# A change to a kernel

A Trainium2 kernel in raw Bass. Each change is traced through the code before it is run; then its result is given, and at the end why.

## The inputs

From the reference program:

~~~python
kernel_name = 'mk_decoder_preln_d1_seqx_r8_6a9439'
~~~

The reference program's inputs, by name, type and shape:

~~~text
x: float32 [4, 256, 128]
ctx_1024: float32 [4, 64, 128]
L0_attn_w_qkv: float32 [128, 384]
L0_attn_ln_w: float32 [128]
L0_attn_w_proj: float32 [128, 128]
L0_xattn_ln_gamma: float32 [128]
L0_xattn_ln_beta: float32 [128]
L0_xattn_w_q: float32 [128, 1024]
L0_xattn_w_kv: float32 [128, 2048]
L0_xattn_w_out: float32 [1024, 128]
L0_xattn_b_out: float32 [128]
L0_xattn_gate: float32 [1]
L0_ffn_router_w: float32 [16, 128]
L0_ffn_bias: float32 [16]
L0_ffn_gate_w: float32 [16, 128, 128]
L0_ffn_up_w: float32 [16, 128, 128]
L0_ffn_down_w: float32 [16, 128, 128]
L0_ffn_sh_gate_w: float32 [128, 256]
L0_ffn_sh_up_w: float32 [128, 256]
L0_ffn_sh_down_w: float32 [256, 128]
~~~

## The kernel

This version passes the check below. Parts that the changes do not touch are left out, as marked.

~~~python
from contextlib import ExitStack
import concourse.bass as bass
from concourse import mybir
F32 = mybir.dt.float32
F32R = mybir.dt.float32r
ALU = mybir.AluOpType
ACT = mybir.ActivationFunctionType
AX = mybir.AxisListType
P = 128
QUAD = 32
def decoder_layer(
    nc: bass.Bass,
    x_in: bass.AP,
    ctx_in: bass.AP,
    w_qkv: bass.AP,
    ln_w: bass.AP,
    w_proj: bass.AP,
    gamma: bass.AP,
    beta: bass.AP,
    w_q: bass.AP,
    w_kv: bass.AP,
    w_out: bass.AP,
# ... lines 23 to 33 left out
):
    B, T, D = x_in.shape
    NT = B * T // P
    TPB = T // P
    LS = 32
    HD = 8
    H1 = D // HD
    NR = 4
    NG = P // LS
    HR = H1 // NR
    VA = HR * (HD + 1)
    CTX = ctx_in.shape[1]
    INNER = w_q.shape[1]
    DH = 64
    H2 = INNER // DH
    NPAIR = H2 // 2
    E, _, F = gate_w.shape
    NSH = sh_gate_w.shape[1] // F
    NE = E + NSH
    NGRP = 4
    EPG = E // NGRP
    TOPK = 4
    CHUNK = 512
    NCH = B * T // CHUNK
    TPC = CHUNK // P
    RING = 4
    SPREAD = 8
    LN_EPS = 1e-5
    RMS_EPS = 1e-6
    NEG = -3.0e38
    assert D == P and F == P and CTX == 64 and HR == 4 and NR * QUAD == P and LS == QUAD
    with ExitStack() as ctx:
        def sb(name, shape, dt=F32):
            return ctx.enter_context(nc.sbuf_tensor(name, shape, dt))
        def sem(name):
            return ctx.enter_context(nc.semaphore(name))
        wide = ctx.enter_context(nc.psum_tensor("banks", [P, 8, 512], F32))
# ... lines 71 to 91 left out
        act_hi = sb("act_hi", [P, 3, CHUNK], F32R)
        act_lo = sb("act_lo", [P, 3, CHUNK], F32R)
# ... lines 94 to 179 left out
        stored = sem("stored")
        zeroed = sem("zeroed")
        vbd_zero = sem("vbd_zeroed")
        late_r = sem("late_constants")
# ... lines 184 to 231 left out
        sub2_s = sem("sub2")
        p2_s = sem("exp2")
        sum2_s = sem("sum2")
        rs2_s = sem("rs2")
# ... lines 236 to 238 left out
        o2_s = sem("out2")
        res2_s = sem("residual2")
        wsplit_hi = sem("w_hi")
        wsplit_lo = sem("w_lo")
        x3T_s = sem("x3T_copied")
        x3hi_s = sem("x3hi")
        x3lo_s = sem("x3lo")
        lg_s = sem("logits")
        eneg_s = sem("exp_logits")
        route = sem("route_step")
# ... lines 249 to 258 left out
        scale_s = sem("act_scaled")
        ahi_s = sem("act_hi")
        alo_s = sem("act_lo")
# ... lines 262 to 265 left out
        XA = [bank[n] for n in (0, 1, 6, 7)]
        XB = [bank[n] for n in (2, 3, 4, 5)]
        PV, P1T = bank[4], bank[5]
        FOLD = 6
# ... lines 270 to 273 left out
        YTCOL, PROJCOL = NR * VA, NR * VA + P
        DOWN_SPLITS = {0: (0, 1), 1: (2, 3), 2: (4, 5), 3: (6,), 4: (7,), 5: (8,)}
        UNITS = [("sh", 0, 0), ("sh", 1, 0), ("ex", 0, 0), ("sh", 0, 1), ("sh", 1, 1)]
        UNITS += [("ex", e, 0) for e in range(1, RING)] + [("ex", e, 1) for e in range(RING)]
        UNITS += [("ex", e, c) for e in range(RING, E) for c in range(NCH)]
        NK = len(UNITS)
        NS = NK - NCH
        ROUTED = [k for k in range(NS) if UNITS[k][0] == "ex"]
        def chunk(k):
            return UNITS[k][2]
        def weight_no(k):
            kind, e, c = UNITS[k]
            return e if kind == "sh" else NSH + e
        def uses_over(n):
            return max(k for k in range(NK) if weight_no(k) == n) + 1
        def act_of(k):
            return act[:, k % 8, :] if k % 8 < 4 else act_more[:, k % 8 - 4, :]
        def units_of_chunk(c):
            return [k for k in range(NS) if chunk(k) == c]
        SUM = [bank[5], bank[6]]
        SUMT = [bank[7], bank[4]]
        LAST_BANKS = ((0, 0, 1, 1), (2, 3, 5, 6))
# ... lines 296 to 311 left out
        STEPS = 2 * NT + 3
# ... lines 313 to 322 left out
        def copies_before(u, banks=None):
            n = unit_no[u]
            return max([m + 1 for m in range(n) if fold_banks(units[m]) & (banks or fold_banks(u))], default=0)
        def units_of(i, part):
            return units_at[i][part] if i in units_at else []
# ... lines 328 to 359 left out
            def load_next(n):
                sp.wait_ge(wsplit_lo, n - RING + 1)
                load_expert(n - NSH, n % RING)
# ... lines 363 to 393 left out
        def _(pool):
# ... lines 395 to 401 left out
            def norm_apply(n, t, dst):
# ... lines 403 to 406 left out
                pool.tensor_scalar(dst, x[:, t, :], nmean[:, n, t, :], rstd[:, n, t, :],
                                   ALU.add, ALU.mult).then_inc(xn_s[n], 1)
            pool.memset(zero_col[:, :], 0.0).then_inc(zeroed, 1)
            pool.memset(half[:, :], -0.5).then_inc(zeroed, 1)
            pool.memset(ident[:, :], 0.0).then_inc(zeroed, 1)
            pool.memset(causal4[:, :, :], 0.0).then_inc(zeroed, 1)
            pool.memset(headsel[:, :], 1.0).then_inc(zeroed, 1)
            pool.memset(keep[:, :, :], 1.0).then_inc(zeroed, 1)
            pool.wait_ge(zeroed, 6)
            pool.affine_select(out=ident[:, :], in_=ident[:, :], compare_op=ALU.not_equal, fill=1.0, base=0,
                               pattern=[[-1, P]], channel_multiplier=1).then_inc(ident_r, 1)
# ... lines 418 to 448 left out
            def late_constants():
                pool.memset(keep[:, :, 0:1], 0.0).then_inc(late_r, 1)
# ... lines 451 to 491 left out
            late_constants()
            for i in range(STEPS):
                if 2 <= i < NT + 2:
                    norm_scale(1, i - 2, 1.0 + LN_EPS, LN_EPS * LN_EPS)
# ... lines 496 to 511 left out
            def split_next(n):
                pool.wait_ge(u_s, uses_over(n - RING))
                split_weights(n, n % RING, n // RING)
# ... lines 515 to 529 left out
        def _(sc):
            def copy_xnT(p):
                sc.wait_ge(xT_s[0], p + 1)
                sc.copy(xnT[:, p, :], XA[p][:, 0:2 * P]).then_inc(xnT_s, 1)
# ... lines 534 to 538 left out
            def copy_q(p):
                sc.copy(q_raw[:, p, :, :], XB[p].rearrange("p (a n d) -> p a n d", a=2, n=2)[:, :, 0, :]).then_inc(q_s, 1)
            def copy_qT(p):
                sc.wait_ge(qTp_s, p + 1)
                sc.copy(qT[:, p, :], XA[p][:, 0:2 * P]).then_inc(qT_s, 1)
# ... lines 544 to 552 left out
            def gate_tanh():
                sc.wait_ge(rowb_l, 32)
                sc.activation(tgate[:, :], rowb[:, E:E + 1], ACT.Tanh).then_inc(tg_r, 1)
# ... lines 556 to 566 left out
            def copy_yT(t):
                sc.wait_ge(yTp_s, t + 1)
                if t >= 2:
                    sc.wait_ge(o1_s, t - 1)
                sc.copy(yT[:, t % 2, :], PV[:, YTCOL:YTCOL + P]).then_inc(yT_s, 1)
            def copy_fold(u, part=None):
                kind, j = u
                if part == 1 and kind not in ("A", "VW"):
                    return
                sc.wait_ge(f_ready, unit_no[u] + 1)
                if kind == "ctx":
                    sc.copy(ctxT[:, :, :].rearrange("p b s -> p (b s)"), bank[7][:, 0:B * CTX]).then_inc(f_copied, 1)
                elif kind == "wq":
                    sc.activation(wqT[:, :, :].rearrange("p j d -> p (j d)"),
                                  wide[:, 4:6, :].rearrange("p n s -> p (n s)"), ACT.Copy,
                                  scale=float(DH) ** -0.5).then_inc(f_copied, 1)
                elif kind == "kv":
                    sc.copy(kv_sb[:, j, :, :].rearrange("p m s -> p (m s)"),
                            bank[min(fold_banks(u))]).then_inc(f_copied, 1)
                elif kind == "A":
                    for n in range(2):
                        if n == part or part is None:
                            sc.copy(qk_fold[:, :, 4 * j + 2 * n:4 * j + 2 * n + 2, :].rearrange("p b n s -> p n b s"),
                                    bank[FOLD + n].rearrange("p (n b s) -> p n b s", n=2, b=B)
                                    ).then_inc(f_copied if n else half_s, 1)
                elif kind == "x2":
                    if j == 0:
                        sc.wait_ge(small_l, 32)
                    sc.activation(xn2T[:, j, :], T1[:, XN2COL:XN2COL + 2 * P], ACT.Identity, scale=gamma_col[:, :],
                                  bias=beta_col[:, :]).then_inc(f_copied, 1)
                elif kind == "rw":
                    sc.copy(rwT[:, :], T1[:, RWCOL:RWCOL + E]).then_inc(f_copied, 1)
                else:
                    if j == 0:
                        sc.wait_ge(tg_r, 1)
                        sc.wait_ge(dsplit_lo, NE // 2)
                    for n in range(2):
                        if n == part or part is None:
                            sc.activation(vo_fold[:, 2 * j + n, :, :].rearrange("p b d -> p (b d)"), bank[FOLD + n], ACT.Copy,
                                          scale=tgate[:, :]).then_inc(f_copied if n else half_s, 1)
            def exp2(t):
                p = p2[:, t % 4, :, :].rearrange("p h k -> p (h k)")
                sc.wait_ge(sub2_s, t + 1)
                sc.activation(p, p, ACT.Exp).then_inc(p2_s, 1)
            def copy_p2T(t):
                for n in range(2):
                    sc.wait_ge(p2T_s, 2 * t + n + 1)
                    if t >= 1:
                        sc.wait_ge(o2_s, t)
                    sc.copy(p2T[:, 4 * n:4 * n + 4, :].rearrange("p j q -> p (j q)"), PT2[n]).then_inc(p2Tc_s, 1)
            def silu(k):
                sc.wait_ge(h_s, k + 1)
                if k >= 2:
                    sc.wait_ge(g_s, k - 1)
                sc.activation(sil[:, k % 2, :], bank[2 * (k % 2)], ACT.Silu).then_inc(sil_s, 1)
            def round_act(k):
                if k in ROUTED:
                    sc.wait_ge(scale_s, ROUTED.index(k) + 1)
                else:
                    sc.wait_ge(g_s, k + 1)
                if k >= 3:
                    sc.wait_ge(y_s, k - 2)
                sc.copy(act_hi[:, k % 3, :], act_of(k)).then_inc(ahi_s, 1)
            def copy_combT(c):
                sc.wait_ge(combTp_s, c + 1)
                sc.copy(combT[:, c * CHUNK:(c + 1) * CHUNK], bank[4][0:E, :]).then_inc(combT_s, 1)
            def copy_sum(c):
                sc.wait_ge(y_s, units_of_chunk(c)[-1] + 1)
                sc.copy(ysum[:, c, :], SUM[c]).then_inc(ysum_s, 1)
            def copy_x3T(t):
                sc.wait_ge(xT_s[2], t + 1)
                if t >= 2:
                    sc.wait_ge(x3lo_s, t - 1)
                    sc.wait_ge(lg_s, t - 1)
                sc.copy(x3T[:, t % 2, :], T1[:, X3COL:X3COL + P]).then_inc(x3T_s, 1)
                sc.wait_ge(x3T_s, t + 1)
                sc.copy(x3hi[:, t * P:(t + 1) * P], x3T[:, t % 2, :]).then_inc(x3hi_s, 1)
            early, late = slice(0, TPC), slice(TPC, NT)
            def exp_logits(ts):
                sc.wait_ge(lg_s, ts.stop)
                sc.activation(eneg[:, ts, :].rearrange("p t e -> p (t e)"), T1[:, LGCOL + ts.start * E:LGCOL + ts.stop * E],
                              ACT.Exp, scale=-1.0).then_inc(eneg_s, 1)
            sc.dma_start(x[:, 1, :], x_in.rearrange("b (n p) d -> b p n d", p=P)[0][:, 1, :]).then_inc(x_in_s[0], 16)
            sc.dma_start(lnw_col[:, :], ln_w.rearrange("(p o) -> p o", o=1)).then_inc(lnw_l, 16)
            sc.wait_ge(zeroed, 1)
            sc.copy(vbd[:, NT // 2:NT, :, :, :, :].rearrange("p t g r h d -> p (t g r h d)"),
                    zero_col[:, 0:1].to_broadcast([P, NT // 2 * NG * NR * VA])).then_inc(vbd_zero, 1)
            copy_xnT(0)
            square(0)
            copy_xnT(1)
            copy_fold(("ctx", 0))
            copy_q(0)
            square(1)
            copy_qT(0)
            copy_xnT(2)
            copy_q(1)
            copy_fold(("wq", 0))
            copy_v(0)
            square(2)
            copy_q(2)
            copy_qT(1)
            copy_fold(("kv", 0))
            copy_xnT(3)
            copy_v(1)
            square(3)
            copy_q(3)
            copy_qT(2)
            copy_fold(("kv", 1))
            copy_qT(3)
            copy_v(2)
            copy_v(3)
            for i in range(NT):
                if i >= 1:
                    copy_p1T(i - 1)
                for u in units_of(i, 0):
                    copy_fold(u)
                exp1(i)
                for u in units_of(i, 1):
                    copy_fold(u, 0)
                if i >= 1:
                    copy_yT(i - 1)
                for u in units_of(i, 1):
                    copy_fold(u, 1)
                if i == 2:
                    gate_tanh()
            copy_p1T(NT - 1)
            for u in units_of(NT, 0):
                copy_fold(u)
            exp2(0)
            for u in units_of(NT, 1):
                copy_fold(u, 0)
            copy_yT(NT - 1)
            for u in units_of(NT, 1):
                copy_fold(u, 1)
            for i in range(NT + 1, STEPS):
                for u in units_of(i, 0):
                    copy_fold(u)
                if NT + 2 <= i < 2 * NT + 2:
                    copy_p2T(i - NT - 2)
                if i == 2 * NT + 2:
                    round_act(0)
                    round_act(1)
                if NT + 3 <= i:
                    copy_x3T(i - NT - 3)
                if i < 2 * NT:
                    exp2(i - NT)
                if i == 2 * NT - 2:
                    exp_logits(early)
                if i == 2 * NT + 1:
                    silu(0)
                    silu(1)
            exp_logits(late)
            silu(2)
            silu(3)
            copy_combT(0)
            silu(4)
            for k in range(5, 10):
                silu(k)
                round_act(k - 3)
            copy_combT(1)
            silu(10)
            round_act(7)
            silu(11)
            silu(12)
            round_act(8)
            round_act(9)
            silu(13)
            round_act(10)
            round_act(11)
            silu(14)
            round_act(12)
            round_act(13)
            for k in range(15, NK):
                silu(k)
                if k - 1 < NS:
                    round_act(k - 1)
            copy_sum(0)
            copy_sum(1)
            ot = out.rearrange("b (n p) d -> (b n) p d", p=P)
            for t in range(1, NT, 2):
                sc.wait_ge(acc_s, t // TPC + 2 + t)
                sc.dma_start(ot[t], x[:, t, :]).then_inc(stored, 16)
        @block.vector
        def _(dve):
            def norm_stats(n, t):
                dve.wait_ge((res1_s, res2_s)[n - 1], t + 1)
                dve.bn_stats(stats[:, n, t % 2, :], x[:, t, :]).then_inc(bn_s[n], 1)
                dve.wait_ge(bn_s[n], t + 1)
                dve.bn_aggr(mv[:, n, t, :], stats[:, n, t % 2, :]).then_inc(mv_s[n], 1)
            def norm_stats_pair(p):
                dve.wait_ge(x_in_s[p], 32 if p == 0 else 16)
                for t in (2 * p, 2 * p + 1):
                    dve.bn_stats(stats1[:, t, :], x[:, t, :]).then_inc(bn_s[0], 1)
                for t in (2 * p, 2 * p + 1):
                    dve.wait_ge(bn_s[0], t + 1)
                    dve.bn_aggr(mv[:, 0, t, :], stats1[:, t, :]).then_inc(mv_s[0], 1)
            def norm_apply_pair(p):
                dve.wait_ge(rstd_s[0], p + 1)
                for t in (2 * p, 2 * p + 1):
                    dve.tensor_scalar(xn1[:, t, :], x[:, t, :], mv[:, 0, t, 0:1], rstd[:, 0, t, :],
                                      ALU.subtract, ALU.mult).then_inc(xn_s[0], 1)
            def sum_squares(p):
                dve.wait_ge(sq_s, p + 1)
                dve.tensor_reduce(ss[:, p, :], sq[:, p % 2, :, :, :].rearrange("p a n d -> p (a n) d"), AX.X,
                                  ALU.add).then_inc(ss_s, 1)
            def head_mask():
                dve.wait_ge(headsel_r, 2)
                dve.tensor_reduce(hmask[:, :], headsel[:, :].rearrange("p (r h) -> p h r", r=NR), AX.X,
                                  ALU.add).then_inc(hm_r, 1)
                dve.wait_ge(lnw_l, 16)
                dve.wait_ge(hm_r, 1)
                dve.tensor_scalar(hmask[:, :], hmask[:, :], float(HD) ** -0.5, lnw_col[:, :],
                                  ALU.mult, ALU.mult).then_inc(hm_r, 1)
                dve.wait_ge(hm_r, 2)
                dve.tensor_scalar(hmask[:, :], hmask[:, :], lnw_col[:, :], None, ALU.mult).then_inc(hm_r, 1)
            def normalize_k(p):
                dve.wait_ge(rqk_s, p + 1)
                dve.wait_ge(q_s, p + 1)
                dve.tensor_tensor(kn[:, p, :, :], XB[p].rearrange("p (a n d) -> p a n d", a=2, n=2)[:, :, 1, :],
                                  rqk[:, p, :, 1:2].to_broadcast([P, 2, D]), ALU.mult).then_inc(kn_s, 1)
            def build_kbd(p):
                dve.wait_ge(kTp_s, p + 1)
                if p == 0:
                    dve.wait_ge(hm_r, 3)
                for a in range(2):
                    dve.tensor_tensor(kbd[:, 2 * p + a, :, :, :],
                                      XB[p][:, a * P:(a + 1) * P].rearrange("p (g k) -> p g k", g=NG).unsqueeze(2)
                                      .to_broadcast([P, NG, HR, LS]),
                                      hmask[:, :].unsqueeze(1).unsqueeze(3).to_broadcast([P, NG, HR, LS]),
                                      ALU.mult).then_inc(kbd_s, 1)
            def mask1(t):
                dve.wait_ge(S1_s, t + 1)
                if t == 0:
                    dve.wait_ge(const_r, NG)
                if t >= 2:
                    dve.wait_ge(p1_s, t - 1)
                dve.scalar_tensor_tensor(out=s1[:, t % 2, :, :], in0=wide[:, 0:NR, 0:P],
                                         scalar=rqk[:, t // 2, t % 2, 0:1],
                                         in1=causal4[:, :, :].rearrange("p h k -> p (h k)").unsqueeze(1)
                                         .to_broadcast([P, NR, HR * LS]),
                                         op0=ALU.mult, op1=ALU.add).then_inc(sm1_s, 1)
            def max1_sub(t):
                s = s1[:, t % 2, :, :].rearrange("p r (h k) -> p (r h) k", k=LS)
                dve.wait_ge(sm1_s, t + 1)
                dve.tensor_reduce(mx1[:, t % 2, :], s, AX.X, ALU.max).then_inc(mx1_s, 1)
                dve.wait_ge(mx1_s, t + 1)
                dve.tensor_tensor(s, s, mx1[:, t % 2, :].unsqueeze(2).to_broadcast([P, H1, LS]),
                                  ALU.subtract).then_inc(sub1_s, 1)
            def norm_y(t):
                y = PV[:, 0:NR * VA].rearrange("p (h d) -> p h d", d=HD + 1)
                dve.wait_ge(y1_s, t + 1)
# ... lines 818 to 823 left out
            def residual1(t):
                dve.wait_ge(o1_s, t + 1)
                dve.tensor_tensor(x[:, t, :], PV[:, PROJCOL:PROJCOL + P], x[:, t, :], ALU.add).then_inc(res1_s, 1)
            def softmax2_max(t):
                s = wide[:, 2 * (t % 2):2 * (t % 2) + 2, :].rearrange("p b (h k) -> p (b h) k", k=CTX)
                dve.wait_ge(S2_s, t + 1)
                if t >= 2:
                    dve.wait_ge(sub2_s, t - 1)
                dve.tensor_reduce(mx2[:, t % 2, :], s, AX.X, ALU.max).then_inc(mx2_s, 1)
                dve.wait_ge(mx2_s, t + 1)
                if t >= 4:
                    dve.wait_ge(p2T_s, 2 * (t - 3))
                dve.tensor_tensor(p2[:, t % 4, :, :], s,
                                  mx2[:, t % 2, :].unsqueeze(2).to_broadcast([P, H2, CTX]),
                                  ALU.subtract).then_inc(sub2_s, 1)
            def softmax2_sum(t):
                dve.wait_ge(p2_s, t + 1)
                dve.tensor_reduce(sum2[:, t % 2, :], p2[:, t % 4, :, :], AX.X, ALU.add).then_inc(sum2_s, 1)
                dve.wait_ge(sum2_s, t + 1)
                if t >= 2:
                    dve.wait_ge(pn2_s, t - 1)
                dve.reciprocal(rs2[:, t % 2, :], sum2[:, t % 2, :]).then_inc(rs2_s, 1)
                if t == NT - 1:
                    dve.wait_ge(pn2_s, t)
                    norm_p2(dve, t)
            def residual2(t):
                dve.wait_ge(o2_s, t + 1)
                dve.wait_ge(xn_s[1], t + 1)
                dve.tensor_tensor(x[:, t, :], OUT2[:, 0:D], x[:, t, :], ALU.add).then_inc(res2_s, 1)
            def split_x3(t):
                dve.wait_ge(x3hi_s, t + 1)
                dve.tensor_tensor(x3lo[:, t * P:(t + 1) * P], x3T[:, t % 2, :],
                                  x3hi[:, t * P:(t + 1) * P].bitcast(F32), ALU.subtract).then_inc(x3lo_s, 1)
# ... lines 857 to 861 left out
            def views(ts):
                return (r_g[:, n, ts, :] for n in range(4))
            by_group = "p t (g a) -> p t g a"
            def group_scores(ts):
                dve.wait_ge(eneg_s, 1 if ts.start == 0 else 2)
                gs, rank, gsel, pen = views(ts)
                ev = [P, ts.stop - ts.start, E]
                dve.wait_ge(late_r, 1)
                dve.wait_ge(rowb_l, 32)
                then(dve.tensor_scalar(r_a[:, ts, :], eneg[:, ts, :], 1.0, None, ALU.add))
                then(dve.reciprocal(score[:, ts, :], r_a[:, ts, :]))
                then(dve.tensor_tensor(biased[:, ts, :], score[:, ts, :],
                                       rowb[:, 0:E].unsqueeze(1).to_broadcast(ev), ALU.add))
                quads = biased[:, ts, :].rearrange(by_group, g=NGRP)
                sums = pair_sums[:, ts, :, :]
                n_tiles = ts.stop - ts.start
                dve.tensor_tensor(sums[:, :, :, 0:3], quads[:, :, :, 1:4],
                                  quads[:, :, :, 0:1].to_broadcast([P, n_tiles, NGRP, 3]), ALU.add).then_inc(route, 1)
                dve.tensor_tensor(sums[:, :, :, 3:5], quads[:, :, :, 2:4],
                                  quads[:, :, :, 1:2].to_broadcast([P, n_tiles, NGRP, 2]), ALU.add).then_inc(route, 1)
                step[0] += 2
                then(dve.tensor_tensor(sums[:, :, :, 5], quads[:, :, :, 2], quads[:, :, :, 3], ALU.add))
                then(dve.tensor_reduce(gs, sums, AX.X, ALU.max))
            def choose_groups(ts):
                gs, rank, gsel, pen = views(ts)
                n_tiles = ts.stop - ts.start
                gg = [P, n_tiles, NGRP, NGRP]
                other = gs.unsqueeze(2).to_broadcast(gg)
                own = gs.unsqueeze(3).to_broadcast(gg)
                beats = cmp_a[:, ts, :, :]
                then(dve.tensor_tensor(beats, other, own, ALU.is_gt))
                dve.tensor_tensor(beats[:, :, 2:4, 0:2], other[:, :, 2:4, 0:2], own[:, :, 2:4, 0:2],
                                  ALU.is_ge).then_inc(route, 1)
                step[0] += 1
                for g in (1, 3):
                    ins = dve.tensor_tensor(beats[:, :, g, g - 1], gs[:, :, g - 1], gs[:, :, g], ALU.is_ge)
                    ins.then_inc(route, 1)
                    step[0] += 1
                dve.wait_ge(route, step[0])
                then(dve.tensor_reduce(rank, beats, AX.X, ALU.add))
                dve.tensor_scalar(pen, rank, 1.5, -1.0, ALU.is_ge, ALU.mult).then_inc(route, 1)
                step[0] += 1
                then(dve.tensor_scalar(gsel, rank, 1.5, None, ALU.is_lt))
                gsel_e = gsel.unsqueeze(3).to_broadcast([P, n_tiles, NGRP, EPG])
                masked = r_a[:, ts, :].rearrange(by_group, g=NGRP)
                then(dve.tensor_tensor(masked, biased[:, ts, :].rearrange(by_group, g=NGRP), gsel_e, ALU.mult))
                then(dve.tensor_tensor(masked, masked, pen.unsqueeze(3).to_broadcast([P, n_tiles, NGRP, EPG]), ALU.add))
            def choose_experts(ts):
                for t in range(ts.start, ts.stop):
                    dve.max(top8[:, t, :], r_a[:, t, :]).then_inc(route, 1)
                step[0] += ts.stop - ts.start
                dve.wait_ge(route, step[0])
                ev = [P, ts.stop - ts.start, E]
                least = top8[:, ts, TOPK - 1:TOPK].to_broadcast(ev)
                dve.tensor_tensor(r_b[:, ts, :], r_a[:, ts, :], least, ALU.is_gt).then_inc(route, 1)
                step[0] += 1
                then(dve.tensor_tensor(biased[:, ts, :], r_a[:, ts, :], least, ALU.is_equal))
                dve.tensor_reduce(need[:, ts], r_b[:, ts, :], AX.X, ALU.add).then_inc(route, 1)
                step[0] += 1
                then(dve.tensor_tensor_scan(r_c[:, ts, :].rearrange("p t e -> p (t e)"),
                                            keep[:, ts, :].rearrange("p t e -> p (t e)"),
                                            biased[:, ts, :].rearrange("p t e -> p (t e)"), 0.0, ALU.mult, ALU.add))
                then(dve.tensor_tensor(r_c[:, ts, :], r_c[:, ts, :], need[:, ts].unsqueeze(2).to_broadcast(ev),
                                       ALU.add))
            def expert_weights(ts):
                ev = [P, ts.stop - ts.start, E]
                then(dve.scalar_tensor_tensor(out=r_c[:, ts, :], in0=r_c[:, ts, :], scalar=TOPK + 0.5, in1=biased[:, ts, :],
                                              op0=ALU.is_lt, op1=ALU.mult))
                then(dve.tensor_tensor(r_b[:, ts, :], r_b[:, ts, :], r_c[:, ts, :], ALU.add))
                then(dve.tensor_tensor(r_b[:, ts, :], r_b[:, ts, :], score[:, ts, :], ALU.mult))
                then(dve.tensor_reduce(wsum[:, ts], r_b[:, ts, :], AX.X, ALU.add))
                then(dve.tensor_scalar(wsum[:, ts], wsum[:, ts], 1e-20, 1.0 / 2.5, ALU.add, ALU.mult))
                then(dve.reciprocal(wsum[:, ts], wsum[:, ts]))
                dve.tensor_tensor(combine[:, ts, :], r_b[:, ts, :], wsum[:, ts].unsqueeze(2).to_broadcast(ev),
                                  ALU.mult).then_inc(comb_s, 1)
            def multiply(k):
                dve.wait_ge(sil_s, k + 1)
                dve.wait_ge(u_s, k + 1)
                if k >= 8:
                    dve.wait_ge(alo_s, k - 7)
                dve.tensor_tensor(act_of(k), sil[:, k % 2, :], bank[2 * (k % 2) + 1], ALU.mult).then_inc(g_s, 1)
            def rest_act(k):
                dve.wait_ge(ahi_s, k + 1)
                dve.tensor_tensor(act_lo[:, k % 3, :], act_of(k), act_hi[:, k % 3, :].bitcast(F32),
                                  ALU.subtract).then_inc(alo_s, 1)
            early, late = slice(0, TPC), slice(TPC, NT)
            dve.memset(vbd[:, 0:NT // 2, :, :, :, :], 0.0).then_inc(vbd_zero, 1)
            norm_stats_pair(0)
            norm_apply_pair(0)
            norm_stats_pair(1)
            head_mask()
            norm_apply_pair(1)
            norm_stats_pair(2)
            sum_squares(0)
            norm_apply_pair(2)
            norm_stats_pair(3)
            normalize_k(0)
            sum_squares(1)
            build_kbd(0)
            norm_apply_pair(3)
            normalize_k(1)
            sum_squares(2)
            build_kbd(1)
            normalize_k(2)
            sum_squares(3)
            build_kbd(2)
            normalize_k(3)
            build_kbd(3)
            for i in range(NT):
                mask1(i)
                if i >= 2:
                    residual1(i - 2)
                max1_sub(i)
                if i >= 1:
                    norm_y(i - 1)
                if i >= 2:
                    norm_stats(1, i - 2)
            softmax2_max(0)
            residual1(NT - 2)
            norm_stats(1, NT - 2)
            norm_y(NT - 1)
            softmax2_sum(0)
            softmax2_max(1)
            residual1(NT - 1)
            norm_stats(1, NT - 1)
            for i in range(NT + 2, STEPS):
                if NT + 3 <= i:
                    residual2(i - NT - 3)
                    norm_stats(2, i - NT - 3)
                if i < 2 * NT:
                    softmax2_max(i - NT)
                if i < 2 * NT + 1:
                    softmax2_sum(i - NT - 1)
                if i == 2 * NT:
                    dve.wait_ge(zeroed, 6)
                    group_scores(early)
                if i == 2 * NT + 1:
                    choose_groups(early)
                if i == 2 * NT + 2:
                    rest_act(0)
                    rest_act(1)
                if NT + 3 <= i:
                    split_x3(i - NT - 3)
                if i == 2 * NT + 1:
                    multiply(0)
                    multiply(1)
                    choose_experts(early)
            expert_weights(early)
            multiply(2)
            def add_sum(c):
                dve.wait_ge(ysumT_s, c + 1)
                xs = x[:, c * TPC:(c + 1) * TPC, :].rearrange("p t d -> p (t d)")
                dve.tensor_tensor(xs, SUMT[c], xs, ALU.add).then_inc(acc_s, 1)
            def accumulate(k):
                c, e = chunk(k), UNITS[k][1]
                for m in range(TPC):
                    t = c * TPC + m
                    dve.wait_ge(y_s, NS + c * TPC + (m // 2 * 2 + 2 if c == 0 else m + 1))
                    if m == 0:
                        dve.wait_ge(acc_s, c * (TPC + 1) + 1)
                    y = bank[LAST_BANKS[c][m]]
                    y = y[:, m % 2 * D:(m % 2 + 1) * D] if c == 0 else y[:, 0:D]
                    dve.scalar_tensor_tensor(out=x[:, t, :], in0=y, scalar=combine[:, t, e:e + 1], in1=x[:, t, :],
                                             op0=ALU.mult, op1=ALU.add).then_inc(acc_s, 1)
            multiply(3)
            group_scores(late)
            multiply(4)
            choose_groups(late)
            for k in range(5, 10):
                multiply(k)
                rest_act(k - 3)
                if k == 5:
                    choose_experts(late)
                if k == 6:
                    expert_weights(late)
            multiply(10)
            rest_act(7)
            multiply(11)
            multiply(12)
            rest_act(8)
            rest_act(9)
            multiply(13)
            rest_act(10)
            rest_act(11)
            multiply(14)
            rest_act(12)
            rest_act(13)
            for k in range(15, NK):
                multiply(k)
                if k - 1 < NS:
                    rest_act(k - 1)
            for k in range(NS, NK):
                add_sum(chunk(k))
                accumulate(k)
        @block.tensor
        def _(pe):
            def keep_busy(times, where):
                for _ in range(times):
                    pe.transpose(where[:, 0:P], ident[:, :], ident[:, :])
            def transpose_xn1(p):
                pe.wait_ge(xn_s[0], 2 * (p + 1))
                if p == 3:
                    pe.wait_ge(f_copied, unit_no[("ctx", 0)] + 1)
                for a in range(2):
                    last = pe.transpose(XA[p][:, a * P:(a + 1) * P], xn1[:, 2 * p + a, :], ident[:, :])
                last.then_inc(xT_s[0], 1)
            def project_qk(p):
                if p == 0:
                    pe.wait_ge(wqkv_l, 16)
                pe.wait_ge(xnT_s, p + 1)
                if p == 2:
                    pe.wait_ge(f_copied, unit_no[("wq", 0)] + 1)
                for a in range(2):
                    last = pe.matmul(XB[p][:, 2 * a * D:2 * (a + 1) * D], xnT[:, p, a * P:(a + 1) * P],
                                     wqkv_sb[:, 0:2 * D], start=True, stop=True)
                last.then_inc(qk_s, 1)
            def transpose_q(p):
                pe.wait_ge(q_s, p + 1)
                for a in range(2):
                    last = pe.transpose(XA[p][:, a * P:(a + 1) * P], q_raw[:, p, a, :], ident[:, :])
                last.then_inc(qTp_s, 1)
            def project_v(p):
                pe.wait_ge(qT_s, p + 1)
                for a in range(2):
                    for h in range(HR):
                        wv = wqkv_sb[:, 2 * D:3 * D].rearrange("p (r h d) -> p r h d", r=NR, h=HR)[:, :, h, :]
                        for g in range(NG):
                            tok = slice(a * P + LS * g, a * P + LS * (g + 1))
                            last = pe.matmul(XA[p][QUAD * h:QUAD * (h + 1), 2 * P + tok.start:2 * P + tok.stop],
                                             xnT[:, p, tok], wv, start=True, stop=True)
                last.then_inc(v_s, 1)
            def transpose_k(p):
                pe.wait_ge(kn_s, p + 1)
                for a in range(2):
                    last = pe.transpose(XB[p][:, a * P:(a + 1) * P], kn[:, p, a, :], ident[:, :])
                last.then_inc(kTp_s, 1)
            def transpose_xn3(t):
                pe.wait_ge(xn_s[2], t + 1)
                if t == 0:
                    pe.wait_ge(f_copied, len(units))
                else:
                    pe.wait_ge(x3T_s, t)
                if t == TPC:
                    pe.wait_ge(eneg_s, 1)
                pe.transpose(T1[:, X3COL:X3COL + P], xn3[:, t % 2, :], ident[:, :]).then_inc(xT_s[2], 1)
            def scores1(t):
                p, a = t // 2, t % 2
                if t == 0:
                    pe.wait_ge(vbd_s, 2)
                    pe.wait_ge(kbd_s, 4)
                    pe.wait_ge(f_copied, unit_no[("kv", 1)] + 1)
                if t == 2 * (t // 2):
                    pe.wait_ge(qT_s, t // 2 + 1)
                    pe.wait_ge(kbd_s, t + 2)
                if t >= 1:
                    pe.wait_ge(sm1_s, t)
                for g in range(NG):
                    for r in range(NR):
                        rows = slice(QUAD * r, QUAD * (r + 1))
                        last = pe.matmul(wide[QUAD * g:QUAD * (g + 1), r, 0:P],
                                         qT[rows, p, a * P + LS * g:a * P + LS * (g + 1)],
                                         kbd[rows, t, g, :, :].rearrange("p h k -> p (h k)"), start=True, stop=True)
                last.then_inc(S1_s, 1)
            def transpose_p1(t):
                pe.wait_ge(p1_s, t + 1)
                if t == 0:
# ... lines 1128 to 1213 left out
            def scores2(t):
                b = t // TPB
                pe.wait_ge(f_copied, unit_no[("x2", t // 2)] + 1)
                if t == 0:
                    pe.wait_ge(sm1_s, NT)
                    pe.wait_ge(f_copied, unit_no[("A", NPAIR // 2 - 1)] + 1)
                if t >= 2:
                    pe.wait_ge(sub2_s, t - 1)
                fold_b = qk_fold[:, b, :, :].rearrange("p h s -> p (h s)")
                for n in range(2):
                    last = pe.matmul(wide[:, 2 * (t % 2) + n, :], xn2T[:, t // 2, t % 2 * P:(t % 2 + 1) * P], fold_b[:, n * 512:(n + 1) * 512],
                                     start=True, stop=True)
                last.then_inc(S2_s, 1)
            def transpose_p2(t):
                pe.wait_ge(pn2_s, t + 1)
                if t == 0:
                    pe.wait_ge(res1_s, NT)
                    pe.wait_ge(f_copied, unit_no[("VW", NPAIR // 2 - 1)] + 1)
                if t >= 1:
                    pe.wait_ge(p2Tc_s, 2 * t)
                for n in range(2):
                    for j in range(4):
                        m = 2 * (4 * n + j)
                        last = pe.transpose(PT2[n][:, j * P:(j + 1) * P],
                                            p2[:, t % 4, m:m + 2, :].rearrange("p h k -> p (h k)"), ident[:, :])
                    last.then_inc(p2T_s, 1)
            def output2(t, half_no):
                b = t // TPB
                pe.wait_ge(p2Tc_s, 2 * t + half_no + 1)
                if half_no == 0 and t == 0:
                    pe.wait_ge(bias_in, 1)
                if half_no == 0 and t >= 1:
                    pe.wait_ge(res2_s, t)
                for j in range(half_no * NPAIR // 2, (half_no + 1) * NPAIR // 2):
                    last = pe.matmul(OUT2[:, 0:D], p2T[:, j, :], vo_fold[:, j, b, :],
                                     start=(j == 0), stop=(j == NPAIR - 1))
                if half_no == 1:
                    last.then_inc(o2_s, 1)
            def logits(t):
                pe.wait_ge(x3T_s, t + 1)
                pe.matmul(T1[:, LGCOL + t * E:LGCOL + (t + 1) * E], x3T[:, t % 2, :], rwT[:, :], start=True, stop=True).then_inc(lg_s, 1)
            def gate_up(k):
                c, slot = chunk(k), weight_no(k) % RING
                pe.wait_ge(wsplit_lo, weight_no(k) + 1)
                if k == 0 or k == 3:
                    pe.wait_ge(x3lo_s, TPC * (c + 1))
                if k < 2:
                    pe.wait_ge(sub2_s, NT - 1 + k)
                else:
                    pe.wait_ge(g_s, k - 1)
                cols = slice(c * CHUNK, (c + 1) * CHUNK)
                h, u = bank[2 * (k % 2)], bank[2 * (k % 2) + 1]
                pe.matmul(h, gu_lo[:, slot, 0, :], x3hi[:, cols], start=True, stop=False)
                pe.matmul(h, gu_hi[:, slot, 0, :], x3lo[:, cols], start=False, stop=False)
                pe.matmul(h, gu_hi[:, slot, 0, :], x3hi[:, cols], start=False, stop=True).then_inc(h_s, 1)
                pe.matmul(u, gu_lo[:, slot, 1, :], x3hi[:, cols], start=True, stop=False)
                pe.matmul(u, gu_hi[:, slot, 1, :], x3lo[:, cols], start=False, stop=False)
                pe.matmul(u, gu_hi[:, slot, 1, :], x3hi[:, cols], start=False, stop=True).then_inc(u_s, 1)
            def down(k):
                c, n = chunk(k), weight_no(k)
                pe.wait_ge(alo_s, k + 1)
                if k == 0:
                    pe.wait_ge(dsplit_lo, NE // 2)
                    pe.wait_ge(p2Tc_s, 2 * NT)
                first, last = k == units_of_chunk(c)[0], k == units_of_chunk(c)[-1]
                pe.matmul(SUM[c], dn_lo[:, n, :], act_hi[:, k % 3, :], start=first, stop=False)
                pe.matmul(SUM[c], dn_hi[:, n, :], act_lo[:, k % 3, :], start=False, stop=False)
                pe.matmul(SUM[c], dn_hi[:, n, :], act_hi[:, k % 3, :], start=False, stop=last).then_inc(y_s, 1)
            def transpose_combine(c):
                pe.wait_ge(comb_s, c + 1)
                if c == 0:
                    pe.wait_ge(res2_s, NT)
                else:
                    pe.wait_ge(combT_s, c)
                for m in range(TPC):
                    last = pe.transpose(bank[4][0:E, m * P:(m + 1) * P], combine[:, c * TPC + m, :], ident[:, :])
                last.then_inc(combTp_s, 1)
            def transpose_sum(c):
                pe.wait_ge(ysum_s, c + 1)
                if c == 0:
                    pe.wait_ge(eneg_s, 2)
                for m in range(TPC):
                    last = pe.transpose(SUMT[c][:, m * D:(m + 1) * D], ysum[:, c, m * P:(m + 1) * P], ident[:, :])
                last.then_inc(ysumT_s, 1)
            def down_last(k):
                c = chunk(k)
                pe.wait_ge(g_s, k + 1)
                if c == NCH - 1:
                    pe.wait_ge(ysum_s, NCH)
                for m in range(TPC):
                    y = bank[LAST_BANKS[c][m]]
                    y = y[:, m % 2 * D:(m % 2 + 1) * D] if c == 0 else y[:, 0:D]
                    pe.matmul(y, act_of(k)[:, m * P:(m + 1) * P], dn_last[:, :], start=True,
                              stop=True).then_inc(y_s, 1)
            pe.wait_ge(ident_r, 1)
            keep_busy(17, T1)
            transpose_xn1(0)
            keep_busy(3, XA[2])
            project_qk(0)
            transpose_xn1(1)
            fold(("ctx", 0))
            project_qk(1)
            transpose_q(0)
            transpose_xn1(2)
            keep_busy(4, XB[3])
            transpose_k(0)
            fold(("wq", 0))
            project_v(0)
            project_qk(2)
            transpose_q(1)
            fold(("kv", 0))
            transpose_xn1(3)
            transpose_k(1)
            project_v(1)
            project_qk(3)
            transpose_q(2)
            fold(("kv", 1))
            transpose_k(2)
            project_v(2)
            transpose_q(3)
            scores1(0)
            transpose_k(3)
            project_v(3)
            for i in range(NT):
                if i >= 1:
                    transpose_p1(i - 1)
                if i >= 2:
                    project_out(i - 2)
                for u in units_of(i, 0):
                    fold(u)
                if i >= 1:
                    values1(i - 1)
                for u in units_of(i, 1):
                    fold(u)
                if i + 1 < NT:
                    scores1(i + 1)
                else:
                    scores2(0)
                if i >= 1:
                    transpose_y(i - 1)
            transpose_p1(NT - 1)
            project_out(NT - 2)
            scores2(1)
            for u in units_of(NT, 0):
                fold(u)
            values1(NT - 1)
            for u in units_of(NT, 1):
                fold(u)
            transpose_y(NT - 1)
            project_out(NT - 1)
            for u in units_of(NT + 1, 0):
                fold(u)
            scores2(2)
            for i in range(NT + 2, STEPS):
                if i + 1 < 2 * NT:
                    scores2(i + 1 - NT)
                for u in units_of(i, 0):
                    fold(u)
                if i < 2 * NT + 2:
                    transpose_p2(i - NT - 2)
                if NT + 3 <= i < 2 * NT:
                    transpose_xn3(i - NT - 3)
                if i < 2 * NT + 2:
                    output2(i - NT - 2, 0)
                    output2(i - NT - 2, 1)
                if i == 2 * NT + 2:
                    down(0)
                    down(1)
                if i >= 2 * NT:
                    transpose_xn3(i - NT - 3)
                if NT + 3 <= i:
                    logits(i - NT - 3)
                if i == 2 * NT - 1:
                    gate_up(0)
                if i == 2 * NT:
                    gate_up(1)
                if i == 2 * NT + 1:
                    gate_up(2)
            gate_up(3)
            transpose_combine(0)
            gate_up(4)
            for k in range(5, 10):
                gate_up(k)
                down(k - 3)
            transpose_combine(1)
            gate_up(10)
            down(7)
            gate_up(11)
            gate_up(12)
            down(8)
            down(9)
            gate_up(13)
            down(10)
            down(11)
            gate_up(14)
            down(12)
            for k in range(15, NK):
                gate_up(k)
                down(k - 2)
            transpose_sum(0)
            down_last(NS)
            transpose_sum(1)
            down_last(NS + 1)
_INS = ["x", "ctx_1024", "L0_attn_w_qkv", "L0_attn_ln_w", "L0_attn_w_proj", "L0_xattn_ln_gamma", "L0_xattn_ln_beta",
        "L0_xattn_w_q", "L0_xattn_w_kv", "L0_xattn_w_out", "L0_xattn_b_out", "L0_xattn_gate", "L0_ffn_router_w",
        "L0_ffn_bias", "L0_ffn_gate_w", "L0_ffn_up_w", "L0_ffn_down_w", "L0_ffn_sh_gate_w", "L0_ffn_sh_up_w",
        "L0_ffn_sh_down_w"]
def kernel(**inputs):
    import numpy as _np
    import concourse.bacc as _bacc
    from concourse import mybir as _mybir
    from concourse.bass_utils import run_bass_kernel_spmd as _run
    nc = _bacc.Bacc("TRN2", target_bir_lowering=False, num_devices=1)
    arrays, args = {}, []
    for name in _INS:
        a = _np.ascontiguousarray(inputs[name])
        arrays[f"in_{name}_dram"] = a
        args.append(nc.dram_tensor(f"in_{name}_dram", a.shape, _mybir.dt.from_np(a.dtype), kind="ExternalInput").ap())
    out = nc.dram_tensor("out_dram", inputs["x"].shape, F32, kind="ExternalOutput").ap()
    decoder_layer(nc, *args, out)
    r = _run(nc, [arrays], core_ids=[0])
    return r.results[0]["out_dram"]
~~~

## The check

Each version is built for the chip and then run in the instruction-level simulator with its race detector on. The run must end, and the outputs must be finite and agree with the reference within bounds. A version can fail by a data race, a semaphore race, a deadlock, NaN or inf, wrong values, a read of memory that it has not written, or a refusal by the build. The simulator fills memory that was never written with NaN and refuses most reads of bytes that still belong to an earlier tile.

## Change 1, to the kernel above

~~~diff
--- before.py
+++ after.py
@@ -698,48 +698,42 @@
             copy_yT(NT - 1)
             for u in units_of(NT, 1):
                 copy_fold(u, 1)
-            for i in range(NT + 1, STEPS):
+            for i in range(NT + 1, 2 * NT):
                 for u in units_of(i, 0):
                     copy_fold(u)
-                if NT + 2 <= i < 2 * NT + 2:
+                if NT + 2 <= i:
                     copy_p2T(i - NT - 2)
-                if i == 2 * NT + 2:
-                    round_act(0)
-                    round_act(1)
                 if NT + 3 <= i:
                     copy_x3T(i - NT - 3)
-                if i < 2 * NT:
-                    exp2(i - NT)
+                exp2(i - NT)
                 if i == 2 * NT - 2:
                     exp_logits(early)
-                if i == 2 * NT + 1:
-                    silu(0)
-                    silu(1)
+            silu(0)
+            silu(1)
+            copy_p2T(NT - 2)
+            copy_x3T(NT - 3)
+            round_act(0)
+            copy_p2T(NT - 1)
+            copy_x3T(NT - 2)
+            round_act(1)
+            silu(2)
+            copy_x3T(NT - 1)
             exp_logits(late)
-            silu(2)
             silu(3)
             copy_combT(0)
-            silu(4)
-            for k in range(5, 10):
+            for k in range(4, 10):
+                silu(k)
+                if k >= 5:
+                    round_act(k - 2)
+            copy_combT(1)
+            for k in range(10, 12):
+                silu(k)
+                round_act(k - 2)
+            silu(12)
+            for k in range(13, NK):
                 silu(k)
                 round_act(k - 3)
-            copy_combT(1)
-            silu(10)
-            round_act(7)
-            silu(11)
-            silu(12)
-            round_act(8)
-            round_act(9)
-            silu(13)
-            round_act(10)
-            round_act(11)
-            silu(14)
-            round_act(12)
-            round_act(13)
-            for k in range(15, NK):
-                silu(k)
-                if k - 1 < NS:
-                    round_act(k - 1)
+            round_act(NS - 1)
             copy_sum(0)
             copy_sum(1)
             ot = out.rearrange("b (n p) d -> (b n) p d", p=P)
@@ -984,30 +978,34 @@
             softmax2_max(1)
             residual1(NT - 1)
             norm_stats(1, NT - 1)
-            for i in range(NT + 2, STEPS):
+            for i in range(NT + 2, 2 * NT):
                 if NT + 3 <= i:
                     residual2(i - NT - 3)
                     norm_stats(2, i - NT - 3)
-                if i < 2 * NT:
-                    softmax2_max(i - NT)
-                if i < 2 * NT + 1:
-                    softmax2_sum(i - NT - 1)
-                if i == 2 * NT:
-                    dve.wait_ge(zeroed, 6)
-                    group_scores(early)
-                if i == 2 * NT + 1:
-                    choose_groups(early)
-                if i == 2 * NT + 2:
-                    rest_act(0)
-                    rest_act(1)
+                softmax2_max(i - NT)
+                softmax2_sum(i - NT - 1)
                 if NT + 3 <= i:
                     split_x3(i - NT - 3)
-                if i == 2 * NT + 1:
-                    multiply(0)
-                    multiply(1)
-                    choose_experts(early)
+            residual2(NT - 3)
+            norm_stats(2, NT - 3)
+            softmax2_sum(NT - 1)
+            multiply(0)
+            multiply(1)
+            split_x3(NT - 3)
+            residual2(NT - 2)
+            norm_stats(2, NT - 2)
+            rest_act(0)
+            dve.wait_ge(zeroed, 6)
+            group_scores(early)
+            split_x3(NT - 2)
+            residual2(NT - 1)
+            norm_stats(2, NT - 1)
+            rest_act(1)
+            choose_groups(early)
+            multiply(2)
+            split_x3(NT - 1)
+            choose_experts(early)
             expert_weights(early)
-            multiply(2)
             def add_sum(c):
                 dve.wait_ge(ysumT_s, c + 1)
                 xs = x[:, c * TPC:(c + 1) * TPC, :].rearrange("p t d -> p (t d)")
@@ -1027,29 +1025,28 @@
             group_scores(late)
             multiply(4)
             choose_groups(late)
-            for k in range(5, 10):
-                multiply(k)
-                rest_act(k - 3)
-                if k == 5:
-                    choose_experts(late)
-                if k == 6:
-                    expert_weights(late)
+            multiply(5)
+            choose_experts(late)
+            multiply(6)
+            rest_act(2)
+            rest_act(3)
+            multiply(7)
+            expert_weights(late)
+            rest_act(4)
+            multiply(8)
+            rest_act(5)
+            multiply(9)
+            rest_act(6)
             multiply(10)
             rest_act(7)
             multiply(11)
+            rest_act(8)
             multiply(12)
-            rest_act(8)
             rest_act(9)
-            multiply(13)
-            rest_act(10)
-            rest_act(11)
-            multiply(14)
-            rest_act(12)
-            rest_act(13)
-            for k in range(15, NK):
+            for k in range(13, NK):
                 multiply(k)
-                if k - 1 < NS:
-                    rest_act(k - 1)
+                rest_act(k - 3)
+            rest_act(NS - 1)
             for k in range(NS, NK):
                 add_sum(chunk(k))
                 accumulate(k)
@@ -1364,52 +1361,59 @@
             for u in units_of(NT + 1, 0):
                 fold(u)
             scores2(2)
-            for i in range(NT + 2, STEPS):
+            for i in range(NT + 2, 2 * NT):
                 if i + 1 < 2 * NT:
                     scores2(i + 1 - NT)
                 for u in units_of(i, 0):
                     fold(u)
-                if i < 2 * NT + 2:
-                    transpose_p2(i - NT - 2)
-                if NT + 3 <= i < 2 * NT:
+                if i == 2 * NT - 1:
+                    gate_up(0)
+                transpose_p2(i - NT - 2)
+                if NT + 3 <= i:
                     transpose_xn3(i - NT - 3)
-                if i < 2 * NT + 2:
-                    output2(i - NT - 2, 0)
-                    output2(i - NT - 2, 1)
-                if i == 2 * NT + 2:
-                    down(0)
-                    down(1)
-                if i >= 2 * NT:
-                    transpose_xn3(i - NT - 3)
+                output2(i - NT - 2, 0)
+                output2(i - NT - 2, 1)
                 if NT + 3 <= i:
                     logits(i - NT - 3)
-                if i == 2 * NT - 1:
-                    gate_up(0)
-                if i == 2 * NT:
-                    gate_up(1)
-                if i == 2 * NT + 1:
-                    gate_up(2)
+            gate_up(1)
+            transpose_p2(NT - 2)
+            transpose_xn3(NT - 3)
+            output2(NT - 2, 0)
+            output2(NT - 2, 1)
+            logits(NT - 3)
+            transpose_p2(NT - 1)
+            output2(NT - 1, 0)
+            output2(NT - 1, 1)
+            transpose_xn3(NT - 2)
+            gate_up(2)
+            logits(NT - 2)
+            down(0)
+            transpose_xn3(NT - 1)
+            down(1)
+            logits(NT - 1)
             gate_up(3)
+            gate_up(4)
             transpose_combine(0)
-            gate_up(4)
-            for k in range(5, 10):
-                gate_up(k)
-                down(k - 3)
+            gate_up(5)
+            gate_up(6)
+            gate_up(7)
+            down(2)
+            gate_up(8)
+            down(3)
+            down(4)
+            gate_up(9)
+            down(5)
             transpose_combine(1)
             gate_up(10)
+            down(6)
+            gate_up(11)
             down(7)
-            gate_up(11)
             gate_up(12)
-            down(8)
-            down(9)
-            gate_up(13)
-            down(10)
-            down(11)
-            gate_up(14)
-            down(12)
-            for k in range(15, NK):
+            for k in range(13, NK):
                 gate_up(k)
-                down(k - 2)
+                down(k - 5)
+            for k in range(NK - 5, NS):
+                down(k)
             transpose_sum(0)
             down_last(NS)
             transpose_sum(1)
~~~

### Trace

1. Hunks in order.
   - ACT: the `STEPS` tail is unrolled. `silu`, `round_act`, `copy_p2T`, `copy_x3T`, `exp_logits(late)` and `copy_combT` are reordered. This touches `sil`, `act_hi`, `x3T`, `p2T`, bank 4, `T1`, and `ahi_s`, `sil_s`, `x3T_s`.
   - DVE: the tail is unrolled and `multiply(0..2)`, `rest_act(0..1)`, `split_x3` and the routing calls are reordered. This touches `act`, `act_lo`, `x3lo`, `g_s`, `alo_s`, `route`.
   - DVE: the later `multiply`/`rest_act` interleave changes so that rests lag by 3.
   - PE: `gate_up(0)` moves ahead of `transpose_p2(5)`, the tail is unrolled, and `down` lags `gate_up` by 5.
   - Pool and SP do not change. No buffer, shape or semaphore is new.

2. Constants. `LAST_BANKS` has two chunks of four tiles, so NCH = 2, TPC = 4, NT = 8. The passing code fixes E = 16 through `NGRP = 4` and six pair sums over groups of four. `DOWN_SPLITS` reaches 8 in pairs, giving NE = 18 and NSH = 2. UNITS has 5 + 3 + 4 + 24 = 36 entries, so NK = 36 and NS = 34. Units 0, 1, 3 and 4 are "sh"; ROUTED begins 2, 5, 6.

3. Does the earlier `gate_up(0)` overwrite scores still being read? It writes banks 0 and 1 at i = 15. It waits `sub2_s >= 7`, meaning `softmax2_max(6)`, the last even reader, has finished. Its `x3lo_s >= 4` needs `split_x3(3)`, issued by DVE at i = 14 from `transpose_xn3(3)` on PE at i = 14. Both precede it, so these waits can be met. The `wsplit_lo >= 1` producer, `split_weights`, is left out and is not judged.

4. Can the unrolled tail lock up through i = 15 and just after? PE issues `gate_up(1)` (`sub2_s >= 8`), `transpose_p2(6)`, `transpose_xn3(5)`, `output2(6)`, `logits(5)`. ACT meets them with `silu(0)`, `silu(1)`, `copy_p2T(6)`, `copy_x3T(5)`. DVE runs `residual2(5)`, `softmax2_sum(7)`, `multiply(0)`, `multiply(1)`, `split_x3(5)`, `residual2(6)`. `output2(7, 0)` waits `res2_s >= 7`, which `residual2(6)` supplies from `o2_s >= 7`, and `output2(6)` precedes it on PE. No printed cycle appears here.

5. Next, tile 7. `down(0)` waits `alo_s >= 1` and `p2Tc_s >= 16`; `rest_act(0)` follows `round_act(0)`, and `copy_p2T(7)` follows that without needing it in return. `transpose_xn3(7)` then waits `x3T_s >= 7`, and `down(1)` waits `alo_s >= 2` from `round_act(1)` and `rest_act(1)`. These waits can be met, so the chain advances to `logits(7)` and `exp_logits(late)`.

6. Can PE write `T1` while ACT reads it? The PSUM page of the Trainium skill warns that two engines in one bank and quadrant collide even at different columns. Each `logits(t)` waits `x3T_s >= t + 1`, and each `transpose_xn3(t)` waits `x3T_s >= t`. No `logits` is placed between a transpose and its own copy. After `logits(7)`, the next printed use of the bank-7 region by PE is `transpose_sum(0)`, which waits `eneg_s >= 2`. The exact `T1` line is left out; the printed waits cover its uses.

7. Ring waits for `sil` and banks 0 to 3: `silu(k)` waits `g_s >= k - 1`, and `gate_up(k)` waits the same. The third trip, k = 2, needs `multiply(0)`; k = 35 needs `multiply(33)`. Both are issued earlier. The wait that reuses `act` at `multiply(8)` is `alo_s >= 1`, from `rest_act(0)`. That order holds.

8. Are all downs and rests still issued? PE: `down` 0, 1, 2, 3, 4, 5, 6, 7, then `down(k - 5)` for k = 13..35 gives 8..30, and `range(31, 34)` gives 31..33: all 34. DVE: rests 0, 1, 2, 3, 4, 5, 6, 7, 8, 9, then `rest_act(k - 3)` gives 10..32, then 33: all 34.

9. Are all rounds issued on ACT? First `round_act(0)` and `round_act(1)`. In `for k in range(4, 10)`, `if k >= 5: round_act(k - 2)` gives 3, 4, 5, 6, 7. `range(10, 12)` gives 8 and 9. `range(13, NK)` with `k - 3` gives 10..32, then `round_act(NS - 1)` gives 33. The removed `round_act(k - 3)` at k = 5 produced unit 2; no new line does. `round_act(2)` is gone, and with it its wait `scale_s >= 1` and one of 34 increments of `ahi_s`.

10. What does `rest_act(2)` do, then? It waits `ahi_s >= 3`. Rounds 0 and 1 give 2, and `round_act(3)` gives the third increment. `round_act(3)` waits `g_s >= 4` and `y_s >= 1`, both reachable: `multiply(3)` and `down(0)` come earlier. It writes slot 3 % 3 = 0. So the wait is met by the wrong unit, and `rest_act(2)` reads `act_hi[:, 2 % 3, :]`, slot 2.

11. Could something have written slot 2 first? The printed writer is `round_act`, and the next for slot 2 is `round_act(5)`. That waits `y_s >= 3`, thus `down(2)`, which waits `alo_s >= 3`, thus `rest_act(2)` itself. Hence the read precedes every printed write of slot 2 on any schedule. `rest_act(2)` is reached after `multiply(6)`, whose `silu(6)` follows `round_act(3)` on ACT; `gate_up(6)` precedes `down(2)` on PE. The bytes are the simulator's fill.

12. Other consequences. `rest_act(2)` also reads `act_of(2)` without the removed `scale_s` wait, so it may race with Pool's `scale_act`. That body and Pool's order are left out, so the race is only possible. If the run went on, `down(2)` would put NaN into `SUM[0]`, and `rest_act(33)` would wait `ahi_s >= 34` against a total of 33, a certain hang at the end. Both lie after step 10's read.

13. Weighing: the unwritten read of `act_hi` slot 2 by `rest_act(2)` is certain on the printed lines and is met first. The NaN spread and the missing final increment follow it, and the race on `act_of(2)` depends on unseen Pool order. The forecast is a failure at the read of never-written memory.

Verdict before the run: it reads memory that it has not written, or goes out of bounds (chance of passing: 2 in 100).

### Result

The version failed with a data race.

~~~text
RaceCondition: Single-core race (core 0)
READ(act) without proper synchronization with prior op WRITE(act) which is Pool instruction #143, but this READ is only synchronized with Pool instructions through #140.
Prior Instruction I-497 :  PL TensorTensor wait:S[combine_spread0]>=16 out=[dt.float32@act_set+1024:[[2048, 128], [1, 512]]] in=[dt.float32@act_set+1024:[[2048, 128], [1, 512]], dt.float32@vbd_set:[[4608, 128], [1, 512]]] op=AluOpType.mult  update:S[act_scaled]++1
Current Instruction I-1667 : DVE TensorTensor wait:S[act_hi]>=3 out=[dt.float32r@act_lo_set+1024:[[1536, 128], [1, 512]]] in=[dt.float32@act_set+1024:[[2048, 128], [1, 512]], dt.float32@act_hi_set+1024:[[1536, 128], [1, 512]]] op=AluOpType.subtract  update:S[act_lo]++1
~~~

## Trying a fix

Steps 9 and 12 found it: without `round_act(2)`, `rest_act(2)` passes `S[act_hi]>=3` on unit 3. DVE I-1667 reads `act` at +1024 synchronized through Pool #140; the scaling write I-497 is #143. One `round_act(2)` must return, before `round_act(3)` and after `copy_combT(0)`.

~~~diff
--- before.py
+++ after.py
@@ -724,6 +724,5 @@
             for k in range(4, 10):
                 silu(k)
-                if k >= 5:
-                    round_act(k - 2)
+                round_act(k - 2)
             copy_combT(1)
             for k in range(10, 12):
~~~

At k = 4 the loop now issues `round_act(2)`, which waits `scale_s >= 1` and writes slot 2; `ahi_s` then reaches 34 in unit order. The new risk is a lock-up: ACT now waits for Pool before `silu(5)`. Yet `copy_combT(0)`, `multiply(2)` and `gate_up(4)` come without `silu(5)`, and `gate_up(5)` needs only `multiply(3)`. Pool's left-out order likely agrees, so passing is favoured. Chance of passing: 90 in 100.

The patched version passed the check.

The run confirms that one `round_act(2)` after `silu(4)` cures the fault; it was not run on a chip. The reorder stays; `silu(5)` now queues behind Pool's scaling of unit 2. All 34 rounds are issued, and the run found no other fault. "`gate_up(5)` needs only `multiply(3)`" is false: it also waits `wsplit_lo >= 4`. Placing the call "after `copy_combT(0)`" rests on left-out Pool and spread code.

## Why change 1 failed

The Trainium skill's overview page says that engines run in parallel and synchronize only through semaphores. A count names no unit, so it carries an earlier wait only if an increment that it needs is ordered after that wait, or after one that implies it. Before the change, `round_act(2)` waited `scale_s >= 1` before its own increment. A chip would be harmed: `rest_act(2)` may take unscaled values and an `act_hi` slot without unit 2's rounding.

The trace in hindsight. Step 9 found the cause; steps 12 and 13 ranked its effects wrongly. Step 12 called the race "only possible" and step 13 put the unwritten `act_hi` slot first, yet one DVE instruction reads both operands, and the checker stopped on `act`.

In the printed lines only `round_act` waits on `scale_s`. Unit 3 is not in `ROUTED`, and the next routed call, `round_act(5)`, lies behind `rest_act(2)` by step 11's own chain. The removed wait thus had no printed substitute on `scale_s`, and the unordered access should have ranked at least level with the unwritten read, which no run reported.

The end hang of step 12 follows from its counts but was not run. Step 6 is slightly off: `transpose_xn3(0)` waits `f_copied`, not `x3T_s`.

To carry over. When a software pipeline is reordered, list every unit index issued on each engine; for a skipped call, follow the waits it carried to every instruction that its semaphore released, since a count can be met by the next unit and leave another engine's write unordered.
